# A change to a kernel

A Trainium2 kernel in Tile. Each change is traced through the code before it is run; then its result is given, and at the end why.

## The inputs

From the reference program:

~~~python
kernel_name = 'mk_flamingo_gated_d1_seqx_r8_f94d82'
~~~

The reference program's inputs, by name, type and shape:

~~~text
x: float32 [64, 128, 128]
ctx_1024: float32 [64, 77, 128]
g_xattn: float32 [1]
g_ffn: float32 [1]
L0_xattn_Wk: float32 [128, 128]
L0_xattn_Wq: float32 [128, 128]
L0_xattn_Wv: float32 [128, 128]
L0_ffn_sim_matrix: float32 [128, 16]
L0_ffn_gates: float32 [16]
L0_ffn_q_proj: float32 [16, 128, 128]
L0_ffn_k_proj: float32 [16, 128, 128]
L0_ffn_v_proj: float32 [16, 128, 128]
L0_ffn_o_proj: float32 [16, 128, 128]
~~~

## The kernel

This version passes the check below. Parts that the changes do not touch are left out, as marked.

~~~python
import math
import numpy as np
from contextlib import ExitStack
import concourse.bass as bass
import concourse.tile as tile
from concourse import mybir
from concourse.masks import make_identity
from concourse._compat import with_exitstack
F32 = mybir.dt.float32
BF16 = mybir.dt.bfloat16
I32 = mybir.dt.int32
AF = mybir.ActivationFunctionType
ALU = mybir.AluOpType
AX = mybir.AxisListType
LN_EPS = 1e-5
NORM_EPS = 1e-12
@with_exitstack
def gated_xattn_moe_kernel(
    ctx: ExitStack,
    tc: tile.TileContext,
    x: bass.AP,
    cx: bass.AP,
# ... lines 23 to 34 left out
):
    nc = tc.nc
    B, T, C = x.shape
    S = cx.shape[1]
    E = sim.shape[1]
    P = 128
    assert T == P and C == P and S <= P
    G = 4
    NG = B // G
    NT = G * T
    RB = 8
    assert RB * E == P
    PAIRS = [
# ... lines 48 to 56 left out
    NPAIR = len(PAIRS)
    NTILE = B * T // P
    NFIX = 2 * NTILE
    NMORE = 104
    HALF = NTILE // 2
    SPARE = HALF - 1
    def grown(k):
        if k == 0:
            return 0, 0
        spread = 6 + 0.3 * k
        return max(0, math.ceil(1.44 * k - spread)), math.floor(1.44 * k + spread)
    def tiles_at(j):
        at = [t for t in range(HALF) if grown(t)[0] <= j < grown(t + 1)[1]]
        for k in range(HALF, 0, -1):
            if NMORE - grown(k)[1] <= j < NMORE - grown(k - 1)[0]:
                at.append(NTILE - k)
        if grown(HALF)[0] <= j < NMORE - grown(HALF)[0]:
            at.append(SPARE)
        return min(at), max(at)
    assert sorted(PAIRS) == [(a, b) for a in range(E) for b in range(a + 1, E)]
    NI = 256
    LIFT = 1024.0
    assert LIFT > G * T
    NOFF = 5
    NB = 16
    assert NFIX + NMORE <= NI and NFIX == P
    ROW = C + E
    SROW = ROW + 8
    SCALE = 1.0 / math.sqrt(C)
    LATER = mybir.DependencyInfo(mybir.DependencyClass.NoSync, mybir.DependencyReason.DATA)
    FP16 = mybir.dt.float16
    SYNC = mybir.DependencyInfo(mybir.DependencyClass.Sync, mybir.DependencyReason.DATA)
    IN_RANGE = "made on the chip from counts that add up to the number of tokens"
    const = ctx.enter_context(tc.tile_pool(name="const", bufs=1))
    dram = ctx.enter_context(tc.tile_pool(name="dram", bufs=1, space=bass.MemoryType.DRAM))
    xrow = dram.tile([B * T, ROW], F32, tag="xrow", name="xrow")
    qkvrow = dram.tile([B * T, 3 * C], F32, tag="qkvrow", name="qkvrow")
    orow = dram.tile([B * T, C], F32, tag="orow", name="orow")
    ident = const.tile([P, P], F32, tag="ident", name="ident")
    make_identity(nc, ident)
    WST = 4 * C
    w_all = const.tile([P, E, WST], F32, tag="w_all", name="w_all")
    w_flat = w_all.rearrange("p e c -> p (e c)")
    SLOT = {"q": 0, "k": 1, "v": 2, "o": 3}
    def proj(n, e):
        return w_all[:, e, SLOT[n] * C : (SLOT[n] + 1) * C]
    tg_x = const.tile([P, 1], F32, tag="tg_x", name="tg_x")
    tg_f = const.tile([P, 1], F32, tag="tg_f", name="tg_f")
    std = const.tile([P, B], F32, tag="std", name="std")
    flag = const.tile([1, 1], I32, tag="flag", name="flag")
    def softmax(small, psc, ex, n, scale=None, many=G, scaled=False):
        nm = small.tile([P, G], F32, tag="nm", name=f"nm_{n}")[:, :many]
        nc.vector.tensor_reduce(nm, psc, AX.X, ALU.max, negate=True)
        if scale is None and not scaled:
            nc.vector.tensor_scalar_mul(nm, nm, SCALE)
        elif scale is not None:
            nc.vector.tensor_mul(nm, nm, scale)
        sums = small.tile([P, G], F32, tag="sums", name=f"sums_{n}")[:, :many]
        for j in range(many):
            nc.scalar.activation(
# ... lines 117 to 119 left out
                bias=nm[:, j : j + 1],
                scale=scale[:, j : j + 1] if scale is not None else 1.0 if scaled else SCALE,
                accum_out=sums[:, j : j + 1],
            )
        return sums
    def transposed(bank, pool, src, rows, cols, tag, n, copy=None, many=G, later=None):
        pt = bank(f"pt_{tag}_{n}")
        for j in range(many):
# ... lines 128 to 132 left out
            if later is not None and j == 0:
                tc.add_manual_dep(made.ins, later.ins.name, LATER, reason="between stages")
        dst = pool.tile([cols, G * rows], F32, tag=tag, name=f"{tag}_{n}")
        (copy or nc.scalar.copy)(dst[:, : many * rows], pt[:cols, : many * rows])
        return dst
    def between(bank, n, old, kind):
        unused = bank("unused")
        for k in range(n):
            new = nc.tensor.matmul(unused[:, :P], ident, ident, start=True, stop=True)
            if k == 0:
                tc.add_manual_dep(new.ins, old.ins.name, kind, reason="between stages")
            else:
                tc.add_manual_dep(new.ins, done.ins.name, LATER, reason="between stages")
            done = new
        return done
    def by_batch(rows, b0, n, lo, hi):
        return rows[b0 * T : (b0 + n) * T, lo:hi].rearrange("(b t) c -> t b c", t=T)
    def in_steps(streams, at_once=1):
        running, step = [], 0
        while streams or running:
            for _ in range(at_once if step == 0 else 1):
                if streams:
                    running.append(streams.pop(0))
            for s in list(running):
                if next(s, "done") == "done":
                    running.remove(s)
            step += 1
    @with_exitstack
    def first_stage(ctx, keep, begun):
        con = ctx.enter_context(tc.tile_pool(name="con_a", bufs=1))
        io = ctx.enter_context(tc.tile_pool(name="io", bufs=8))
        rows = ctx.enter_context(tc.tile_pool(name="rows", bufs=5))
        work = ctx.enter_context(tc.tile_pool(name="work", bufs=3))
        small = ctx.enter_context(tc.tile_pool(name="small", bufs=6))
        route_p = ctx.enter_context(tc.tile_pool(name="route", bufs=2))
        ps = ctx.enter_context(tc.tile_pool(name="ps_a", bufs=8, space=bass.MemoryType.PSUM))
        def c(tag, shape, dtype=F32):
            return con.tile(shape, dtype, tag=tag, name=tag)
        def bank(name, dtype=F32):
            return ps.tile([P, 512 if dtype == F32 else 1024], dtype, tag="tmp", name=name)
        def iota(name, shape, pattern, base, mult, dtype=F32):
            raw = c(f"{name}_i", shape, I32)
            nc.gpsimd.iota(raw, pattern=pattern, base=base, channel_multiplier=mult)
            done = c(name, shape, dtype)
            nc.gpsimd.tensor_copy(done, raw)
            return done
        def load(g):
            xt = io.tile([P, G, ROW], F32, tag="xt", name=f"xt_{g}")
            nc.sync.dma_start(xt[:, :, 0:C], x[g * G : (g + 1) * G].rearrange("b t c -> t b c"))
            ct = io.tile([S, G, C], F32, tag="ct", bufs=4, name=f"ct_{g}")
            nc.sync.dma_start(ct, cx[g * G : (g + 1) * G].rearrange("b s c -> s b c"))
            return xt, ct
# ... lines 185 to 194 left out
        mhalf = c("mhalf", [P, 2 * RB])
        nc.gpsimd.memset(mhalf, -0.5)
        ones = c("ones", [P, P])
        nc.gpsimd.memset(ones, 1.0)
        centre = c("centre", [P, P])
        nc.vector.tensor_scalar(centre, ident, -1.0 / C, None, ALU.add)
        minus1 = c("minus1", [P, 1])
        nc.gpsimd.memset(minus1, -1.0)
        nc.scalar.activation(gate_sb, gate_sb, AF.Sigmoid)
        nc.scalar.activation(tg_x, tg_x, AF.Tanh)
# ... lines 205 to 221 left out
        nc.vector.tensor_scalar_max(sim_rn, pn[:, 0:E], NORM_EPS * NORM_EPS)
        nc.gpsimd.tensor_tensor(sim_rn, sim_rn, mhalf, ALU.pow)
        nc.vector.tensor_mul(sim_sq, sim_sb, sim_rn)
        nc.tensor.matmul(pn[:, E : 2 * E], centre, sim_sq, start=True, stop=True)
# ... lines 226 to 230 left out
        for k in range(3):
            nc.gpsimd.tensor_copy(keys[k][:, :, S:], sn[:, None, :].to_broadcast([P, G, E]))
        def routing_constants():
            rank = iota("rank", [P, E], [[-1, E]], E, 0)
            identb = c("identb", [P, P], BF16)
            nc.gpsimd.tensor_copy(identb, ident)
            onesb = c("onesb", [P, P], BF16)
            nc.gpsimd.memset(onesb, 1.0)
            below = keep.tile([P, P], F32, tag="below", name="below")
            nc.gpsimd.affine_select(
                below,
                ones,
# ... lines 243 to 248 left out
            belowb = keep.tile([P, P], BF16, tag="belowb", name="belowb")
            nc.gpsimd.tensor_copy(belowb, below)
            made["below"] = below
            made["lifted"] = c("lifted", [P, P], BF16)
# ... lines 253 to 256 left out
        def pair_constants():
# ... lines 258 to 264 left out
            member = keep.tile([NPAIR, E], BF16, tag="member", name="member")
# ... lines 266 to 276 left out
            for t in range(NTILE):
                table[[t, NTILE + t], 0] = t + 1
                table[[t, NTILE + t], 1] = NFIX - 2 - 3 * t + (0 if t < HALF else NFIX + NMORE)
                k = t + 1 if t < HALF else NTILE - t
                lo, hi = grown(k)
                table[t, 2:] = -2 * k - (lo + hi) / 2, ((hi - lo) / 2 + 0.25) ** 2
            table[NTILE, 2:] = -NFIX - NMORE / 2, (NMORE / 2 + 0.25) ** 2
            spread = keep.tile([NTILE, 3 * NTILE + 1], BF16, tag="spread", name="spread")
            limits = const.tile([P, 4], F32, tag="limits", name="limits")
# ... lines 286 to 290 left out
            rest = (SPARE * C, SPARE * 3 * C, SPARE * SROW, 0, SPARE * SROW + ROW)
            last = np.zeros((P, 1))
            last[:NOFF, 0] = rest
            rounds = np.repeat(T * NB * np.arange(B // NB)[None, :] - 1, P, 0)
            wide = np.concatenate([tok + T * (b % NB) + 1, t0, t0 + T, rounds, last], 1)
            facts = const.tile([P, wide.shape[1]], F32, tag="facts", name="facts")
            whole = np.repeat(np.concatenate([np.arange(P) - (P / 2 - 0.5), T * np.arange(NTILE)])[None, :], P, 0)
            whole_h = keep.tile([P, P + NTILE], FP16, tag="whole", name="whole")
# ... lines 299 to 311 left out
            items_b = const.tile([P, more.shape[1]], BF16, tag="items_b", name="items_b")
# ... lines 313 to 316 left out
        within = keep.tile([P, B], F32, tag="within", name="within")
        pairT = keep.tile([NPAIR, B * T], BF16, tag="pairT", name="pairT")
        in_group = keep.tile([NPAIR, NG], F32, tag="in_group", name="in_group")
        before = keep.tile([NPAIR, NG + 1], F32, tag="before", name="before")
        nc.gpsimd.memset(before[:, 0:1], 0.0)
        active = keep.tile([P, B], F32, tag="active", name="active")
        def statistics(st, src):
            for j in range(G):
                nc.vector.bn_stats(st[:, j, :], src[:, j, 0:C])
        def variance(st, n, nb, more=0.0):
            d, cv = (
                small.tile([P, RB], F32, tag=t, name=f"{t}_{n}")[:, 0:nb] for t in ("apart", "cv")
            )
            st = st[:, 0:nb, :]
            nc.vector.tensor_tensor(d, st[:, :, 1], st[:, :, 4], ALU.subtract)
            nc.vector.tensor_tensor(cv, st[:, :, 2], st[:, :, 5], ALU.add)
            nc.vector.scalar_tensor_tensor(d, d, C / 4.0, d, ALU.mult, ALU.mult)
            nc.vector.scalar_tensor_tensor(cv, cv, more, d, ALU.add, ALU.add)
            return cv
        def centre_weights(e):
            pc = bank(f"pc_{e}")
            at = w_all[:, e, 0 : 3 * C]
            nc.tensor.matmul(pc[:, : 3 * C], centre, at, start=True, stop=True)
            nc.scalar.copy(at, pc[:, : 3 * C])
        made = {"pairs": pair_constants()}
        WEIGHTS_AT = {3: ("q", q_proj), 5: ("k", k_proj), 7: ("v", v_proj), 9: ("o", o_proj)}
        unit_of = [(g // 2, g % 2, 2) for g in range(NG - 2)]
        unit_of += [(NG // 2 - 1, 0, 1), (NG // 2, 0, 1)]
        def group(g):
# ... lines 346 to 357 left out
            if h == 0:
                st = small.tile([P, RB, nc.vector.BN_STATS_DIM], F32, tag="st", name=f"st_x_{u}")
# ... lines 360 to 363 left out
            if h == 0:
                if n > 1:
                    statistics(st[:, G:nb, :], loaded[g + 1][0])
                rs_u = variance(st, f"x_{u}", nb, C * LN_EPS)
                nc.gpsimd.tensor_tensor(rs_u, rs_u, mhalf[:, 0:nb], ALU.pow)
                made[u] = (
                    rows.tile([P, RB, ROW], F32, tag="xr", name=f"xr_{u}"),
                    small.tile([P, RB, nc.vector.BN_STATS_DIM], F32, tag="st2", name=f"st2_{u}"),
# ... lines 372 to 380 left out
            vals = work.tile([S, G, ROW], F32, tag="vals", bufs=5, name=f"vals_{g}")
# ... lines 382 to 403 left out
            ex = work.tile([P, G, S], F32, tag="ex", name=f"ex_{g}")
# ... lines 405 to 408 left out
            gsum = small.tile([P, G], F32, tag="gsum", name=f"gsum_{g}")
# ... lines 410 to 441 left out
            rstd, rn, var, big = (
                small.tile([P, RB], F32, tag=t, name=f"{t}_{u}")[:, 0:nb]
# ... lines 444 to 446 left out
            nc.vector.scalar_tensor_tensor(big, var, NORM_EPS * NORM_EPS, cv, ALU.mult, ALU.max)
            nc.gpsimd.tensor_tensor(rn, big, mhalf[:, 0:nb], ALU.pow)
            yield
            yield
            rank, identb, onesb, belowb = made["route"]
            full = [P, nb, E]
            def t3(tag, dtype=F32):
                return route_p.tile([P, RB, E], dtype, tag=tag, name=f"{tag}_{u}")[:, 0:nb, :]
            def t2(tag):
                return route_p.tile([P, RB], F32, tag=tag, name=f"{tag}_{u}")[:, 0:nb]
            def over_experts(a):
                return a[:, :, None].to_broadcast(full)
            def over_batches(a):
                return a[:, None, :].to_broadcast(full)
            lg = t3("lg")
            read = nc.vector.tensor_tensor(lg, xr[:, :, C:ROW], over_experts(rn), ALU.mult)
            tc.add_manual_dep(read.ins, made["att"].ins.name, LATER, reason="power takes long")
            power = nc.gpsimd.tensor_tensor(rstd, var, mhalf[:, 0:nb], ALU.pow)
            tc.add_manual_dep(power.ins, read.ins.name, SYNC, reason="wanted later")
            nc.gpsimd.tensor_tensor(std[:, b_u : b_u + nb], var, rstd, ALU.mult)
            nc.vector.tensor_tensor(lg, lg, over_batches(gate_sb), ALU.subtract)
            w = t3("w")
# ... lines 469 to 472 left out
            for i in range(2):
# ... lines 474 to 483 left out
                nc.vector.tensor_tensor(one, over_batches(rank), over_experts(first), ALU.is_equal)
                picked.append(one)
                if i == 0:
                    left = t3("left")
# ... lines 488 to 494 left out
            twoT = work.tile([P, P], BF16, tag="twoT", name=f"twoT_{u}")[: nb * E, :]
# ... lines 496 to 510 left out
            at = work.tile([P, RB, NPAIR], BF16, tag="at", bufs=2, name=f"at_{u}")
            for k in range(n):
# ... lines 513 to 538 left out
                )
                nc.gpsimd.tensor_tensor(
                    before[:, gg + 1 : gg + 2],
                    before[:, gg : gg + 1],
# ... lines 543 to 562 left out
        most = small.tile([P, 1], F32, tag="most", name="most")
# ... lines 564 to 566 left out
        most1 = keep.tile([1, 1], F32, tag="most1", name="most1")
# ... lines 568 to 572 left out
    def belowb_of(made):
        return made["route"][3]
    @with_exitstack
    def order(ctx, begun, place_i, source, ahead):
        within, pairT, before, belowb, below, keep = (
            begun[n] for n in ("within", "pairT", "before", "belowb", "below", "keep")
        )
# ... lines 580 to 583 left out
        sp = ctx.enter_context(tc.tile_pool(name="order", bufs=1))
        ps = ctx.enter_context(tc.tile_pool(name="ps_o", bufs=1, space=bass.MemoryType.PSUM))
        def t(tag, shape, dtype=F32):
            return keep.tile(shape, dtype, tag=tag, name=tag)
        def bank(tag):
            return ps.tile([P, 512], F32, tag=tag, name=tag)
        MID, COARSE = P / 2 - 0.5, 1.5 * 2.0**30
# ... lines 591 to 627 left out
        nc.vector.tensor_tensor(place, place, pp2[:, :, 0], ALU.add)
        nc.vector.tensor_scalar(hi, place, COARSE, None, ALU.add)
        nc.vector.tensor_scalar(hi, hi, COARSE, None, ALU.subtract)
        nc.vector.tensor_tensor(lo, place, hi, ALU.subtract)
        met = const.tile([P, E], F32, tag="met", name="met")
        metT = t("metT", [E, P], BF16)
        nc.vector.tensor_scalar(met, pe[:, 0:E], 0.0, None, ALU.is_gt)
        nc.vector.tensor_scalar(metT, pe[:E, E : E + P], 0.0, None, ALU.is_gt)
        n_met, n_met_b = t("n_met", [NTILE, 1]), t("n_met_b", [NTILE, 1], BF16)
        nc.vector.tensor_reduce(n_met, met[:NTILE, :], AX.X, ALU.add)
        nc.vector.tensor_copy(n_met_b, n_met)
        pr = bank("pr")
        nc.tensor.matmul(pr[:, 0:E], metT, belowb[:E, :E], start=True, stop=True)
        nc.tensor.matmul(pr[:, E : E + 1], spread[:, :P], n_met_b, start=True, stop=True)
        nc.tensor.matmul(
            pr[: NTILE + 1, E + 1 : E + 2], spread[:, P:], n_met_b, start=True, stop=True
        )
        S1 = NTILE + 1
        odd, odd_b = t("odd", [S1, 1]), t("odd_b", [S1, 1], BF16)
        nc.vector.tensor_tensor(odd, pr[:S1, E + 1 : E + 2], limits[:S1, 2:3], ALU.add)
        nc.vector.tensor_tensor(odd, odd, odd, ALU.mult)
        nc.vector.tensor_tensor(odd_b, odd, limits[:S1, 3:4], ALU.is_gt)
        nc.tensor.matmul(
            pe[0:1, E + P : E + P + 1], odd_b, items_b[:S1, 0:1], start=True, stop=True
        )
        many = t("many", [1, 1])
        nc.vector.tensor_scalar(
            many, pe[0:1, E + P : E + P + 1], 0.5, float(E), ALU.is_gt, ALU.mult
        )
        nc.vector.tensor_tensor(flag, many, begun["most1"], ALU.add)
        pi = bank("pi")[:, : B // NB * NTILE].rearrange("p (r k) -> p r k", k=NTILE)
        at_lo = sp.tile([P, B, P], FP16, tag="at_lo", name="at_lo")
        at_hi = sp.tile([P, B, NTILE], FP16, tag="at_hi", name="at_hi")
        at_id = sp.tile([P, B, NTILE], FP16, tag="at_id", name="at_id")
        K = 8
        for b0 in range(0, B, K):
            r = slice(b0, b0 + K)
            nc.vector.tensor_tensor(
                at_hi[:, r, :],
                colh[:, None, :].to_broadcast([P, K, NTILE]),
                hi[:, r, None].to_broadcast([P, K, NTILE]),
                ALU.is_equal,
            )
            nc.vector.tensor_tensor(
                at_lo[:, r, :],
                col[:, None, :].to_broadcast([P, K, P]),
                lo[:, r, None].to_broadcast([P, K, P]),
                ALU.is_equal,
            )
            for b in range(b0, b0 + K):
                nc.scalar.mul(at_id[:, b, :], at_hi[:, b, :], ids[:, b : b + 1])
                last = nc.tensor.matmul(
                    pi[:, b // NB, :],
                    at_lo[:, b, :],
                    at_id[:, b, :],
                    start=(b % NB == 0),
                    stop=(b % NB == NB - 1),
                )
        between(lambda _: bank("po"), 8, last, LATER)
        R = [P, B // NB, NTILE]
        whose, found = t("whose", R), t("found", [P, NTILE])
        nc.vector.scalar_tensor_tensor(
            whose, pi, 0.0, rounds[:, :, None].to_broadcast(R), ALU.is_gt, ALU.mult
        )
        nc.vector.tensor_tensor(whose, whose, pi, ALU.add)
        nc.vector.tensor_reduce(found, whose.rearrange("p r k -> p k r"), AX.X, ALU.add)
        nc.vector.tensor_copy(source, found)
        nc.vector.tensor_scalar(place_i, place, MID, None, ALU.add)
        nc.vector.tensor_copy(ahead, pr[:, 0 : E + 1])
        begun.update(met=met)
    def list_items(sp, bank, ahead, met, limits, facts, items_b, items):
        def t(tag, shape, dtype=F32):
            return sp.tile(shape, dtype, tag=tag, name=tag)
        rest_off = facts[:NOFF, 3 * B + B // NB :]
        H = E // 2
        shift, later, nth2 = t("shift", [P, 1]), t("later", [P, E]), t("nth2", [P, E])
        nc.vector.tensor_tensor(shift, ahead[:, E : E + 1], limits[:, 1:2], ALU.add)
        nc.vector.tensor_scalar(later, ahead[:, 0:E], 1.0 - NTILE, shift, ALU.mult, ALU.add)
        nc.vector.scalar_tensor_tensor(nth2, ahead[:, 0:E], 1.5, later, ALU.is_gt, ALU.mult)
        nc.vector.scalar_tensor_tensor(
            nth2, ahead[:, 0:E], float(NTILE), nth2, ALU.mult, ALU.add
        )
        nth = t("nth", [P, H])
        for half in range(2):
            r = slice(half * NTILE, (half + 1) * NTILE)
            nc.vector.scalar_tensor_tensor(
                nth[r, :],
                nth2[r, :].rearrange("p (k h) -> p k h", h=2)[:, :, half],
                limits[r, 0:1],
                met[r, :].rearrange("p (k h) -> p k h", h=2)[:, :, half],
                ALU.add,
                ALU.mult,
            )
        parts = items_b[:, NI:].rearrange("p (i k o) -> p i k o", i=3, k=H)
        pf = bank("pf")
        for k in range(H):
            is_nth = sp.tile([P, NI], BF16, tag="is_nth", bufs=3, name=f"is_nth_{k}")
            nc.vector.tensor_scalar(
                is_nth, items_b[:, :NI], nth[:, k : k + 1], None, ALU.is_equal
            )
            for i in range(3):
                nc.tensor.matmul(
                    pf[:NOFF, :NI],
                    parts[:, i, k, :],
                    is_nth,
                    start=(k == 0 and i == 0),
                    stop=(k == H - 1 and i == 2),
                )
        nc.vector.tensor_scalar(items, pf[:NOFF, :NI], rest_off, None, ALU.add)
    LOADS = 8
    class Offsets:
        def __init__(self, engine, items, row, first, step=0, start=0, beyond=0):
            self.engine, self.items, self.row, self.first = engine, items, row, first
            self.step, self.start, self.end = step, start, start + beyond
            self.most = (E - 1) * WST if row == 3 else (NTILE - 1) * step + self.end
        def of(self, i):
            if i % LOADS == 0:
                at = self.first + i
                _, self.values = nc.values_load_multi_w_load_instructions(
                    self.items[self.row : self.row + 1, at : at + LOADS],
                    engines=(self.engine.engine,),
                    min_val=0,
                    max_val=self.most,
                    skip_runtime_bounds_check_because=IN_RANGE,
                )
            return self.values[i % LOADS]
        def tile_of(self, i):
            lo, hi = tiles_at(i) if self.first == NFIX else (i, i)
            return nc.s_assert_within(
                self.of(i),
                lo * self.step + self.start,
                hi * self.step + self.end,
                skip_runtime_bounds_check_because=IN_RANGE,
            )
    def in_turn(ready, fixed, more, store, writes, ahead):
        firsts = list(range(NTILE)) if writes else []
        if writes:
            adds = [(t, 1) for t in range(NTILE)]
        else:
            adds = [(0, 0)]
            for t in range(NTILE):
                adds += [(t + 1, 0)] * (t + 1 < NTILE) + [(t, 1)]
        j = known = stored = 0
        last, shared, run = (-1, -1), True, 0
        def do(lo, hi, is_shared, item):
            nonlocal known, last, shared, run
            while known < min(hi + ahead, NTILE):
                ready(known)
                known += 1
            item()
            last, shared, run = (lo, hi), is_shared, 0 if is_shared else run + 1
        while firsts or adds or j < NMORE:
            lo, hi = tiles_at(j) if j < NMORE else (NTILE, NTILE)
            free = lambda x, y: y < last[0] or x > last[1]
            may_share = j < NMORE and not (firsts and firsts[0] <= hi)
            may_add = adds and adds[0][0] < lo
            may_write = firsts and firsts[0] <= hi + 6
            early = j == 0 and adds[0][0] < (firsts[0] - 1 if writes else 3)
            late = may_add and lo >= HALF and adds[0][0] + 2 < lo and run == 1
            choices = [
                (late and free(adds[0][0], adds[0][0]), "add"),
                (early and not writes, "add"),
                (may_share and not shared and free(lo, hi), "share"),
                (may_add and free(adds[0][0], adds[0][0]), "add"),
                (early and free(adds[0][0], adds[0][0]), "add"),
                (may_write and free(firsts[0], firsts[0]), "write"),
                (may_share, "share"),
                (bool(firsts), "write"),
                (True, "add"),
            ]
            kind = next(what for ok, what in choices if ok)
            if kind == "share":
                do(lo, hi, True, lambda: more(j))
                j += 1
            elif kind == "write":
                t = firsts.pop(0)
                do(t, t, False, lambda: fixed(t, 0))
            else:
                t, k = adds.pop(0)
                do(t, t, False, lambda: fixed(t, k))
            done = tiles_at(j)[0] if j < NMORE else NTILE
            done = min([done] + [t for t, _ in adds])
            while stored < done:
                store(stored)
                stored += 1
        assert stored == NTILE
    def apart(made, new):
        for old in made:
            tc.declare_no_dep(new.ins, old.ins, reason="other rows")
        made.append(new)
    def behind(read, written):
        for s in written:
            tc.add_manual_dep(read.ins, s.ins.name, SYNC, reason="rows from all over")
    @with_exitstack
    def project(ctx, source, items, given, xg, acc):
        xt_pool = ctx.enter_context(tc.tile_pool(name="xt_b", bufs=1))
        slots = ctx.enter_context(tc.tile_pool(name="slots", bufs=8))
        ps = ctx.enter_context(tc.tile_pool(name="ps_b", bufs=8, space=bass.MemoryType.PSUM))
        xT = xt_pool.tile([P, NTILE * P], F32, tag="xT", name="xT")
        nc.vector.memset(xg.rearrange("p (t c) -> p t c", c=SROW)[:, :, ROW:], 0.0)
        def fetch(t):
            nc.gpsimd.indirect_dma_start(
                xg[:, t * SROW : t * SROW + ROW],
                None,
                xrow,
                bass.IndirectOffsetOnAxis(ap=source[:, t : t + 1], axis=0),
            )
        def ready(t):
            pt = ps.tile([P, 512], F32, tag="tmp", name=f"ptx_{t}")
            nc.tensor.transpose(pt[:, :P], xg[:, t * SROW : t * SROW + C], ident)
            nc.scalar.copy(xT[:, t * P : (t + 1) * P], pt[:, :P])
        made = []
        def store(t):
            apart(
                made,
                nc.gpsimd.indirect_dma_start(
                    qkvrow,
                    bass.IndirectOffsetOnAxis(ap=source[:, t : t + 1], axis=0),
                    acc[:, t * 3 * C : (t + 1) * 3 * C],
                    None,
                ),
            )
            if t + LEAD < NTILE:
                fetch(t + LEAD)
        at_x = Offsets(nc.scalar, items, 0, NFIX, P)
        at_acc = Offsets(nc.vector, items, 1, NFIX, 3 * C)
        at_w = [Offsets(nc.tensor, items, 3, first) for first in (0, NTILE, NFIX)]
        at_s = [Offsets(nc.vector, items, 4, first, SROW, C, E) for first in (0, NTILE, NFIX)]
        LEAD = 36
        for t in range(LEAD):
            fetch(t)
        def bank(name):
            return ps.tile([P, 512], F32, tag="tmp", name=name)
        list_items(xt_pool, bank, *given, items)
        def weighted(name, slot, w, s, there, add):
            py = ps.tile([P, 512], F32, tag="tmp", name=name)
            products.append(nc.tensor.matmul(
                py[:, : 3 * C], slot, w_flat[:, bass.ds(w, 3 * C)], start=True, stop=True
            ))
            scale = xg[:, bass.ds(s, 1)]
            if add:
                nc.vector.scalar_tensor_tensor(
                    there, py[:, : 3 * C], scale, there, ALU.mult, ALU.add
                )
            else:
                nc.vector.tensor_scalar(there, py[:, : 3 * C], scale, None, ALU.mult)
        def fixed(t, k):
            weighted(
                f"py_{t}_{k}",
                xT[:, t * P : (t + 1) * P],
                at_w[k].of(t),
                at_s[k].tile_of(t),
                acc[:, t * 3 * C : (t + 1) * 3 * C],
                k > 0,
            )
        def more(i):
            slot = slots.tile([P, P], F32, tag="slot", name=f"slot_{i}")
            nc.scalar.copy(slot, xT[:, bass.ds(at_x.tile_of(i), P)])
            there = acc[:, bass.ds(at_acc.tile_of(i), 3 * C)]
            weighted(f"pm_{i}", slot, at_w[2].of(i), at_s[2].tile_of(i), there, True)
        products = []
        in_turn(ready, fixed, more, store, True, 3)
        return made, products[-1]
    @with_exitstack
    def attend(ctx, place_i, stored, last_product, acc):
        io = ctx.enter_context(tc.tile_pool(name="io_c", bufs=5))
        work = ctx.enter_context(tc.tile_pool(name="work_c", bufs=3))
        small = ctx.enter_context(tc.tile_pool(name="small_c", bufs=4))
        ps = ctx.enter_context(tc.tile_pool(name="ps_c", bufs=8, space=bass.MemoryType.PSUM))
        def bank(name):
            return ps.tile([P, 512], F32, tag="tmp", name=name)
        sizes = [1, 1, 2] + [G] * (NG - 1)
        assert sum(sizes) == B
        starts = [sum(sizes[:g]) for g in range(len(sizes))]
        def load(g):
            b0, n = starts[g], sizes[g]
            qkv = acc[:, b0 * 3 * C : (b0 + n) * 3 * C].rearrange("p (b c) -> p b c", b=n)
            queue = nc.scalar if g == 1 else nc.sync
            behind(queue.dma_start(qkv, by_batch(qkvrow, b0, n, 0, 3 * C)), stored)
            return qkv
        loaded = {g: load(g) for g in range(5)}
        made = []
        idle = between(bank, 42, last_product, LATER)
        def group(g):
            b0, n = starts[g], sizes[g]
            qkv = loaded.pop(g)
            if g + 5 < len(sizes):
                loaded[g + 5] = load(g + 5)
            scale = lambda to, at: nc.scalar.mul(to, at, SCALE)
            qT = transposed(
                bank, work, qkv[:, :, 0:C], P, C, "qT", g, copy=scale, many=n,
                later=idle if g == 0 else None,
            )
            kT = transposed(
                bank, work, qkv[:, :, C : 2 * C], P, C, "kT", g, copy=nc.vector.tensor_copy, many=n
            )
            yield
            psc = bank(f"psc2_{g}").rearrange("p (b s) -> p b s", s=P)[:, :n, :]
            for j in range(n):
                nc.tensor.matmul(
                    psc[:, j, :],
                    qT[:, j * P : (j + 1) * P],
                    kT[:, j * P : (j + 1) * P],
                    start=True,
                    stop=True,
                )
            ex = work.tile([P, G, T], F32, tag="ex2", name=f"ex2_{g}")[:, :n, :]
            sums = softmax(small, psc, ex, f"f_{g}", many=n, scaled=True)
            yield
            gsum = small.tile([P, G], F32, tag="gsum2", name=f"gsum2_{g}")[:, :n]
            nc.vector.reciprocal(gsum, sums)
            nc.vector.scalar_tensor_tensor(
                gsum, gsum, tg_f, std[:, b0 : b0 + n], ALU.mult, ALU.mult
            )
            exT = transposed(bank, work, ex, P, P, "ex2T", g, many=n)
            yield
            po = bank(f"po_{g}").rearrange("p (b c) -> p b c", c=C)[:, :n, :]
            for j in range(n):
                nc.tensor.matmul(
                    po[:, j, :],
                    exT[:, j * P : (j + 1) * P],
                    qkv[:, j, 2 * C : 3 * C],
                    start=True,
                    stop=True,
                )
            o = io.tile([P, G, C], F32, tag="o", name=f"o_{g}")
            nc.vector.tensor_tensor(
                o[:, :n, :], po, gsum[:, :, None].to_broadcast([P, n, C]), ALU.mult
            )
            for j in range(n):
                b = b0 + j
                apart(
                    made,
                    nc.gpsimd.indirect_dma_start(
                        orow,
                        bass.IndirectOffsetOnAxis(ap=place_i[:, b : b + 1], axis=0),
                        o[:, j, :],
                        None,
                    ),
                )
        in_steps([group(g) for g in range(len(sizes))], 2)
        return made
    @with_exitstack
    def output(ctx, source, items, xg, scattered, acc):
        io = ctx.enter_context(tc.tile_pool(name="io_d", bufs=6))
        slots = ctx.enter_context(tc.tile_pool(name="slots_d", bufs=8))
        ps = ctx.enter_context(tc.tile_pool(name="ps_d", bufs=8, space=bass.MemoryType.PSUM))
        oT = acc[:, : NTILE * P]
        rows_out = out.rearrange("b t c -> (b t) c")
        sizes = {0: 1, 1: 1, 2: 2}
        sizes.update({t: G for t in range(G, NTILE, G)})
        def bank(name):
            return ps.tile([P, 512], F32, tag="tmp", name=name)
        idle = between(bank, 18, scattered[-4], SYNC)
        def fetch(t):
            n = sizes[t]
            og = io.tile([P, G, C], F32, tag="og", name=f"og_{t}")[:, :n, :]
            queue = nc.scalar if t == 1 else nc.sync
            behind(queue.dma_start(og, by_batch(orow, t, n, 0, C)), scattered)
            pt = bank(f"pto_{t}")
            for j in range(n):
                new = nc.tensor.transpose(pt[:, j * P : (j + 1) * P], og[:, j, :], ident)
                if t == 0:
                    tc.add_manual_dep(new.ins, idle.ins.name, LATER, reason="between stages")
            nc.scalar.copy(oT[:, t * P : (t + n) * P], pt[:, : n * P])
        made = []
        def store(t):
            apart(
                made,
                nc.gpsimd.indirect_dma_start(
                    rows_out,
                    bass.IndirectOffsetOnAxis(ap=source[:, t : t + 1], axis=0),
                    xg[:, t * SROW : t * SROW + C],
                    None,
                ),
            )
        at_x = Offsets(nc.scalar, items, 0, NFIX, P)
        at_acc = Offsets(nc.vector, items, 2, NFIX, SROW)
        at_w = [Offsets(nc.tensor, items, 3, first) for first in (0, NTILE, NFIX)]
        at_s = [Offsets(nc.vector, items, 4, first, SROW, C, E) for first in (0, NTILE, NFIX)]
        def ready(t):
            if t in sizes:
                fetch(t)
        def weighted(name, slot, w, s, there):
            py = ps.tile([P, 512], F32, tag="tmp", name=name)
            nc.tensor.matmul(
                py[:, :C], slot, w_flat[:, 3 * C :][:, bass.ds(w, C)], start=True, stop=True
            )
            scale = xg[:, bass.ds(s, 1)]
            nc.vector.scalar_tensor_tensor(there, py[:, :C], scale, there, ALU.mult, ALU.add)
        def fixed(t, k):
            there = xg[:, t * SROW : t * SROW + C]
            weighted(
                f"pz_{t}_{k}", oT[:, t * P : (t + 1) * P], at_w[k].of(t), at_s[k].tile_of(t), there
            )
        def more(i):
            slot = slots.tile([P, P], F32, tag="slot", name=f"slot_{i}")
            nc.scalar.copy(slot, oT[:, bass.ds(at_x.tile_of(i), P)])
            there = xg[:, bass.ds(at_acc.tile_of(i), C)]
            weighted(f"pn_{i}", slot, at_w[2].of(i), at_s[2].tile_of(i), there)
        in_turn(ready, fixed, more, store, False, 3)
    @with_exitstack
    def dense(ctx):
        io = ctx.enter_context(tc.tile_pool(name="io_f", bufs=2))
        work = ctx.enter_context(tc.tile_pool(name="work_f", bufs=1))
        small = ctx.enter_context(tc.tile_pool(name="small_f", bufs=2))
        scaled = ctx.enter_context(tc.tile_pool(name="scaled", bufs=4))
        wide = ctx.enter_context(tc.tile_pool(name="wide", bufs=1))
        rows = ctx.enter_context(
            tc.tile_pool(name="rows_f", bufs=2, space=bass.MemoryType.DRAM)
        )
        ps_acc = ctx.enter_context(
            tc.tile_pool(name="ps_acc", bufs=4, space=bass.MemoryType.PSUM)
        )
        ps = ctx.enter_context(tc.tile_pool(name="ps_f", bufs=4, space=bass.MemoryType.PSUM))
        def bank(name):
            return ps.tile([P, 512], F32, tag="tmp", name=name)
        for g in range(NG):
            xw = io.tile([P, G, ROW], F32, tag="xw", name=f"xw_{g}")
            nc.sync.dma_start(xw, by_batch(xrow, g * G, G, 0, ROW))
            x1 = xw[:, :, 0:C]
            xT = transposed(bank, work, xw[:, :, 0:C], P, C, "xTd", g)
            wT = transposed(bank, work, xw[:, :, C:ROW], P, E, "wTd", g)
            row = rows.tile([E, NT], F32, tag="row", name=f"row_{g}")
            nc.sync.dma_start(row, wT)
            wb = wide.tile([P, E, NT], F32, tag="wb", name=f"wb_{g}")
            for e0 in range(0, E, 4):
                nc.sync.dma_start(
                    wb[:, e0 : e0 + 4, :], row[e0 : e0 + 4, :].partition_broadcast(P)
                )
            acc = {n: ps_acc.tile([P, NT], F32, tag="acc", name=f"acc_{n}_{g}") for n in "qkv"}
            for e in range(E):
                xs = scaled.tile([P, NT], F32, tag="xs", name=f"xs_{g}_{e}")
# ... lines 1061 to 1066 left out
            for n in "qkv":
                qkvT[n] = work.tile([P, G, T], F32, tag=f"{n}Td", name=f"{n}Td_{g}")
# ... lines 1069 to 1075 left out
            ex = work.tile([P, G, T], F32, tag="ex3", name=f"ex3_{g}")
            sums = softmax(small, psc, ex, f"d_{g}")
            gsum = small.tile([P, G], F32, tag="gsum3", name=f"gsum3_{g}")
# ... lines 1079 to 1092 left out
            oT = work.tile([P, NT], F32, tag="oTd", name=f"oTd_{g}")
            nc.scalar.copy(oT, po)
            acc_o = ps_acc.tile([P, NT], F32, tag="acc", name=f"acc_o_{g}")
            for e in range(E):
                zs = scaled.tile([P, NT], F32, tag="xs", name=f"zs_{g}_{e}")
# ... lines 1098 to 1101 left out
            yT = work.tile([P, G, T], F32, tag="yTd", name=f"yTd_{g}")
# ... lines 1103 to 1116 left out
    place_i = const.tile([P, B], I32, tag="place_i", name="place_i")
    source = const.tile([P, NTILE], I32, tag="source", name="source")
    items = const.tile([NOFF, NI], I32, tag="items", name="items")
    ahead = const.tile([P, E + 1], F32, tag="ahead", name="ahead")
    begun = {}
    with tc.tile_pool(name="keep_a", bufs=1) as keep:
        first_stage(keep, begun)
        acc_pool = ctx.enter_context(tc.tile_pool(name="acc", bufs=1, side="right"))
        acc = acc_pool.tile([P, NTILE * 3 * C], F32, tag="acc", name="acc")
        order(begun, place_i, source, ahead)
        most_active = nc.values_load(
            flag[0:1, 0:1],
            min_val=0,
            max_val=2 * E,
            skip_runtime_bounds_check_because="a count of experts, and E",
        )
    with tc.If(most_active < 3) as sparse:
        with tc.tile_pool(name="ordered", bufs=1) as ordered:
            xg = ordered.tile([P, NTILE * SROW], F32, tag="xg", name="xg")
# ... lines 1136 to 1142 left out
_INS = [
# ... lines 1144 to 1157 left out
_OUTS = [((64, 128, 128), "float32")]
def kernel(**inputs):
# ... lines 1160 to 1166 left out
    for name in _INS:
        a = _np.ascontiguousarray(inputs[name])
        arrays[f"in_{name}_dram"] = a
        args.append(nc.dram_tensor(f"in_{name}_dram", a.shape, _mybir.dt.from_np(a.dtype), kind="ExternalInput").ap())
    for i, (shape, dtype) in enumerate(_OUTS):
        dt = _mybir.dt.from_np(_np.dtype(dtype))
        args.append(nc.dram_tensor(f"out_{i}_dram", shape, dt, kind="ExternalOutput").ap())
# ... lines 1174 to 1179 left out
~~~

## The check

Each version is built for the chip and then run in the instruction-level simulator with its race detector on. The run must end, and the outputs must be finite and agree with the reference within bounds. A version can fail by a data race, a semaphore race, a deadlock, NaN or inf, wrong values, a read of memory that it has not written, or a refusal by the build. The simulator fills memory that was never written with NaN and refuses most reads of bytes that still belong to an earlier tile. Tile gives a tile its slot at its first write; tiles of one tag take their slots in the order in which the code first writes them, while other ready work may be reordered; a deadlock over slots is found when the kernel is built.

## Change 1, to the kernel above

~~~diff
--- before.py
+++ after.py
@@ -825,13 +825,20 @@
         ps = ctx.enter_context(tc.tile_pool(name="ps_b", bufs=8, space=bass.MemoryType.PSUM))
         xT = xt_pool.tile([P, NTILE * P], F32, tag="xT", name="xT")
         nc.vector.memset(xg.rearrange("p (t c) -> p t c", c=SROW)[:, :, ROW:], 0.0)
+        sent = []
+        def in_order(new, last=None):
+            kind = "gather" if last is None else "store"
+            if sent and sent[-1][0] != kind:
+                tc.add_manual_dep(new.ins, sent[-1][1].ins.name, LATER, reason="order of POOL")
+            sent.append((kind, new))
+            return new
         def fetch(t):
-            nc.gpsimd.indirect_dma_start(
+            in_order(nc.gpsimd.indirect_dma_start(
                 xg[:, t * SROW : t * SROW + ROW],
                 None,
                 xrow,
                 bass.IndirectOffsetOnAxis(ap=source[:, t : t + 1], axis=0),
-            )
+            ))
         def ready(t):
             pt = ps.tile([P, 512], F32, tag="tmp", name=f"ptx_{t}")
             nc.tensor.transpose(pt[:, :P], xg[:, t * SROW : t * SROW + C], ident)
@@ -840,12 +847,12 @@
         def store(t):
             apart(
                 made,
-                nc.gpsimd.indirect_dma_start(
+                in_order(nc.gpsimd.indirect_dma_start(
                     qkvrow,
                     bass.IndirectOffsetOnAxis(ap=source[:, t : t + 1], axis=0),
                     acc[:, t * 3 * C : (t + 1) * 3 * C],
                     None,
-                ),
+                ), t),
             )
             if t + LEAD < NTILE:
                 fetch(t + LEAD)
@@ -853,7 +860,7 @@
         at_acc = Offsets(nc.vector, items, 1, NFIX, 3 * C)
         at_w = [Offsets(nc.tensor, items, 3, first) for first in (0, NTILE, NFIX)]
         at_s = [Offsets(nc.vector, items, 4, first, SROW, C, E) for first in (0, NTILE, NFIX)]
-        LEAD = 36
+        LEAD = 24
         for t in range(LEAD):
             fetch(t)
         def bank(name):
~~~

### Trace

1. The diff, hunk by hunk.
   - Hunk 1 adds the list `sent` and the helper `in_order`. The helper puts a NoSync (`LATER`) edge on each kind switch between gathers and stores. `fetch(t)` is wrapped in it and still writes `xg[:, t*SROW : t*SROW+ROW]` from `xrow`.
   - Hunk 2 wraps the scatter in `store(t)`, which reads `acc` and writes `qkvrow`. `fetch(t + LEAD)` still follows it.
   - Hunk 3 changes `LEAD` from 36 to 24, so fewer `xg` tiles are gathered up front. No pool, tag, bank or shape changes.

2. Helper mechanics. `in_order` returns `new`, so `apart(made, ...)` still receives the instruction and `.ins` exists. Calls without `last` are "gather". Stores pass `t`, and `t=0` is not None, so store 0 counts as "store". That closes the typing question.

3. Can the new edges form a cycle? Each one runs from an instruction just created to `sent[-1]`, which was created earlier on the same POOL queue. The first is store 0 after gather 23, then gather 24 after store 0. Data edges that Tile records also point backwards in program order. Adding backward edges gives no cycle, so no deadlock comes from here.

4. Are the edges legal in kind? `LATER` is the same NoSync/DATA object already used in `between`. It adds no semaphore, and correctness of data does not rest on it. Nothing is found here.

5. The remaining question is `LEAD`. `ready(t)` executes `nc.tensor.transpose(pt[:, :P], xg[:, t * SROW : t * SROW + C], ident)`. Its data is written only by `fetch(t)`. Tile orders a read after a write only if the write is traced first. So is `fetch(t)` always called before `ready(t)`? Fetched tiles number `stored + LEAD`. Tiles made ready number `known`, which grows to `hi + ahead` with `ahead = 3`.

6. Constants. B=64, T=P=128, so NTILE=64, HALF=32, SPARE=31, NMORE=104. E=16, ROW=144, SROW=152. `grown(k)` is (max(0, ceil(1.14k-6)), floor(1.74k+6)). The upper values for k=1.. are 7, 9, 11, 12, 14, ..., and for k=14 to 32 they are 30, 32, 33, 35, 37, 39, 40, 42, 44, 46, 47, 49, 51, 52, 54, 56, 58, 59, 61. `grown(32)` is (31, 61).

7. `tiles_at` values. j=0 gives (0,5). j=30 gives (14,31). j=42 gives (21,31) and j=43 gives (21,32). j=59 gives (31,41). For 31 <= j < 73 the line `at.append(SPARE)` keeps 31 in the list, so lo stays 31 for j=59 to 72. Meanwhile hi is 42 at j=60 and 61, 43 at 62 and 63, 44 at 64, 45 at 65 and 66, 46 at 67 and 68, 47 at 69 and 70, 48 at 71, 49 at 72.

8. First trips of `in_turn` with `writes=True`. Write 0, write 1, add 0, write 2, add 1, and so on until write 5, add 4, write 6. Then share 0 is free, since 5 < 6. At this point known=9 and stored=0, against 24 fetched. That is fine.

9. Shares alone would need `hi + 3`, at most 49+3=52 while 31 tiles are stored. 31+24=55 covers that. But writes go further: `may_write = firsts and firsts[0] <= hi + 6`, and `do(t, t, ...)` then raises `known` to t+3. The bound is therefore hi+9, and the write progress has to be followed.

10. Early stretch. From j=1 to 15 each share is preceded by one write (7 to 21), as no add has `adds[0][0] < lo`. With `adds[0]`=5, j=16 takes write 22 and j=17 takes add 5. After that adds and writes alternate roughly with the rise of lo. At j=29 writes 30 and 31 are made.

11. Middle trip. At j=42, lo=21 and `adds[0]`=20, so stored is 20. Write 37 is allowed (37 <= 31+6), which makes known=40. Fetched is 20+24=44, so this holds.

12. Later trips. Adds 27 to 30 fall at j=55, 57, 59 and 60, with writes 42, 43 and 44 at j=54, 56 and 58. After add 30, `adds[0]` is (31,1) and lo is 31, so `may_add` is false until j=73. The line `done = min([done] + [t for t, _ in adds])` gives 31. Stores 0 to 30 are out, and the last gather is `fetch(30 + 24)` = `fetch(54)`.

13. From j=61 on, the choice after each share is a write where allowed, since a share needs `not shared` to come first.
    - Write 45 at j=61, 46 at 62, 47 at 63, 48 at 64, 49 at 65, 50 at 66, 51 at 67.
    - Write 52 at j=68 (52 <= 46+6) gives known=55, so the last is `ready(54)`. That just matches the 55 fetched tiles.
    - Write 53 at j=69 (53 <= 47+6) gives known=56, so `ready(55)` is called.
    
    `fetch(55)` is called only by `store(31)`, which needs done >= 32, first possible once j reaches 73.

14. Does a small slip in the count save it? Writes go on at j=71 (54 <= 48+6) and j=72 (55 <= 49+6), taking known to 58 with stored still 31. An error of one or two in step 13 would still leave `ready(55)` ahead of `fetch(55)`. Under the old value, 31+36=67 covers 58.

15. What do the bytes of tile 55 hold then? They are columns 55*152=8360 to 8487 of `xg`. The only other traced write so far is the `nc.vector.memset` on `[:, :, ROW:]`, which covers columns 144 to 151 of each tile of 152. Shares and fixed items of `project` write `acc`, not `xg`. `xg` is a fresh tile of pool `ordered`, allocated after `keep_a` and the first-stage pools closed, so its bytes are unwritten or an earlier tile's.

16. Could the scheduler still put the gather first? The transpose is traced before the gather, so Tile records gather-after-read. The new edge also holds gather 55 behind store 31. The transpose therefore runs before the data on every schedule.

17. Other effects. `at_s` for the same items reads `xg` scale columns in `ROW - E` to `ROW`. Those for tile 53 and below are fetched. Share hi of 49 is fetched too. The first bad access is the transpose of tile 55.

18. Weighing. The edges are harmless. The lead of 24 is certain to be too short in the stretch where lo stays at 31, on a static order built in Python. The sparse branch lies in `tc.If(most_active < 3)`, the path that the design aims at. The expected failure is a read of `xg` tile 55 before anything wrote it, caught as an unwritten or stale read. NaN downstream is the second possibility.

Verdict before the run: it reads memory that it has not written, or goes out of bounds (chance of passing: 4 in 100).

### Result

The version read memory that it had not written, or went out of bounds.

~~~text
RuntimeError: Attempt to read data for sbuf tensor xg_2594 (id: 490) accessed memory that's potentially conflicting with
  - at_lo_2416 (line 659, id: 485)
~~~

## Trying a fix

Step 13 found this fault. The message's `xg_2594` (id 490) is the gather destination; `at_lo_2416` (line 659, id 485) is the `order` tile whose old bytes remained there. `ready(t)` must have its gather traced first. Ensuring that there, rather than raising `LEAD`, keeps 24.

~~~diff
--- before.py
+++ after.py
@@ -833,5 +833,9 @@
             sent.append((kind, new))
             return new
+        fetched = set()
         def fetch(t):
+            if t in fetched:
+                return
+            fetched.add(t)
             in_order(nc.gpsimd.indirect_dma_start(
                 xg[:, t * SROW : t * SROW + ROW],
@@ -841,4 +845,5 @@
             ))
         def ready(t):
+            fetch(t)
             pt = ps.tile([P, 512], F32, tag="tmp", name=f"ptx_{t}")
             nc.tensor.transpose(pt[:, :P], xg[:, t * SROW : t * SROW + C], ident)
~~~

Every transpose now follows its own gather in the code, so Tile orders it after that write; the set stops a later `store` from gathering the tile again. Gathers 55 to 57 move ahead of store 31, and their `in_order` edges still point backwards, so no cycle arises. No space or bank count changes. The remaining risk is a second fault in the scheduling of the `POOL` edges, which the first one hid. Chance of passing: 91 in 100.

The patched version passed the check.

The pass is consistent with the code, in which no transpose now reads a tile of `xg` before its gather. It does not test either hunk alone, and the patched version was not run on a chip. The patch cures the fault and keeps the 24 gathers up front and the `in_order` edges. It gives up the store-driven prefetch for tiles 55 to 57, whose gathers are now issued from `ready`. The constant `LEAD` is another place to mend: by the count, 27 would do (not run).

## Why change 1 failed

The message names `xg` but no tile of it; that the tile is 55 comes from the count over the code, and the patch bears it out. Tile can order the transpose in `ready(t)` only behind a gather already traced. Gathers traced before the fix number `stored + LEAD`, and that sum has to cover `known` at every item. Before the change it was 31 + 36 = 67 against a `known` of at most 58 while `stored` stood at 31; with 24 it is 55.

A chip would be harmed: `xT` would take stale SBUF data, and the later gather cannot mend the copy already made.

The trace in hindsight. Step 13 decided it. Steps 6, 7, 8, 10, 11, 12 and 14 also recount correctly, including 20 stored at write 37. Step 13 leaves open when `store(31)` comes: at j=73 lo is 32 but add 31 is not yet free, so it follows at j=74. Step 17 omits that write 55 would also read tile 55's scale column. Step 18 assumed that the sparse branch is taken, whose body is left out; the message settles that, and settles step 15's doubt in favour of an earlier tile's bytes. The patched version keeps the `in_order` edges and still traces each gather after what it points back to, so steps 3 and 4 hold there, though the order in step 3 now has gathers 55 to 57 before store 31. Those three gathers carry no `in_order` edge of their own, contrary to the wording of the try, because each follows another gather; the edge there is the one from store 31 back to gather 57.

To carry over. When a prefetch distance shrinks in a statically ordered schedule, compare the largest index consumed with the number fetched at each step, above all where the event that triggers new fetches stalls while consumption goes on.
